# A change to a kernel

A Trainium2 kernel in raw Bass. Each change is traced through the code before it is run; then its result is given, and at the end why.

## The inputs

From the reference program:

~~~python
kernel_name = 'mk_seq_postln_d2_jaxref_r8_128fe3'
~~~

The reference program's inputs, by name, type and shape:

~~~text
L0_attn_x: float32 [16, 256, 128]
L0_attn_Wqkv: float32 [128, 384]
L0_attn_Wproj: float32 [128, 128]
L0_attn_bproj: float32 [128]
L0_attn_q_scale: float32 [8]
L0_attn_k_scale: float32 [8]
L0_ffn_gate_w: float32 [16, 128]
L0_ffn_w1: float32 [16, 128, 512]
L0_ffn_w2: float32 [16, 512, 128]
L1_attn_Wq: float32 [128, 128]
L1_attn_Wk: float32 [128, 128]
L1_attn_Wv: float32 [128, 1024]
L1_attn_Wo: float32 [1024, 128]
L1_ffn_cn_w1: float32 [128, 128]
L1_ffn_cn_b1: float32 [128]
L1_ffn_cn_w2: float32 [128, 64]
L1_ffn_cn_b2: float32 [64]
L1_ffn_cn_w3: float32 [64, 32]
L1_ffn_cn_b3: float32 [32]
L1_ffn_cn_w4: float32 [32, 1]
L1_ffn_cn_b4: float32 [1]
L1_ffn_gc_w1: float32 [128, 64]
L1_ffn_gc_b1: float32 [64]
L1_ffn_gc_w2: float32 [64, 32]
L1_ffn_gc_b2: float32 [32]
L1_ffn_gc_w3: float32 [32, 1]
L1_ffn_gc_b3: float32 [1]
L1_ffn_adaptive_range: float32 [1]
~~~

## The kernel

This version passes the check below. Parts that the changes do not touch are left out, as marked.

~~~python
from contextlib import ExitStack
import concourse.bass as bass
from concourse import mybir
FP32 = mybir.dt.float32
BF16 = mybir.dt.bfloat16
I32 = mybir.dt.int32
U32 = mybir.dt.uint32
ALU = mybir.AluOpType
ACT = mybir.ActivationFunctionType
AX = mybir.AxisListType
P = 128
B, N, C = 16, 256, 128
NB = N // P
T = B * N
H, HD = 16, 8
DV = 64
PAIRS = H // 2
QUADS = H // 4
EPS_LN = 1e-5
EPS_RMS = 1e-8
SCALE = HD ** -0.5
E, FF = 16, 512
CAP = int(1.25 * T / E)
CAP += CAP % 2
SLOTS = E * CAP
FC = FF // P
class Steps:
    def __init__(self, eng, sem, per_batch):
        self.eng, self.sem, self.per_batch = eng, sem, per_batch
# ... lines 30 to 32 left out
    def did(self, ins):
        ins.then_inc(self.sem, 1)
        self.n += 1
    def wait(self):
        self.eng.wait_ge(self.sem, self.base + self.n)
    def end(self):
        assert self.n == self.per_batch, (self.n, self.per_batch)
def at_least(eng, sem, value):
    if not isinstance(value, int) or value > 0:
        eng.wait_ge(sem, value)
# ... lines 43 to 57 left out
def real(b):
    return not isinstance(b, int) or 0 <= b < B
def unrolled(step, ahead, behind):
    for b in range(-ahead, B + behind):
        step(b, b // 2, b % 2)
Q_PARTS = (0, 1, 2, 0, 1, 0)
K_PARTS = (0, 0, 0, 1, 1, 2)
SLOT_LOADS = 2 * len(Q_PARTS)
RINGS = 3
P_RING = 4
# ... lines 68 to 74 left out
GUESS = float(0x5F3759DF)
def constants(nc, k, gate_w, q_scale, k_scale):
    with ExitStack() as ctx:
        sb = lambda name, shape, dt: ctx.enter_context(nc.sbuf_tensor(name, shape, dt))
        sem = lambda name: ctx.enter_context(nc.semaphore(name))
# ... lines 80 to 85 left out
        gps = ctx.enter_context(nc.psum_tensor("gate_ps", [P, E], FP32))
        filled, cut, loaded = sem("filled"), sem("cut"), sem("loaded")
# ... lines 88 to 143 left out
def l0_layer(nc, k, x, Wqkv, Wproj, bproj, w1, w2, x1_d, disp_d):
    SC = 4 * N
    CHUNKS = QUADS * NB
    RING = 4
    VW = 2 * HD
    VQ = 8 * VW + VW
    G2 = NB * H * 2
    def v_first(j):
        return VQ * j - VW * (j % 2)
    with ExitStack() as ctx:
        sb = lambda name, shape, dt: ctx.enter_context(nc.sbuf_tensor("l0_" + name, shape, dt))
        pb = lambda name, shape, dt: ctx.enter_context(nc.psum_tensor("l0_" + name, shape, dt))
        sem = lambda name: ctx.enter_context(nc.semaphore("l0_" + name))
        two = range(2)
# ... lines 158 to 176 left out
        o_sb = sb("o_sb", [P, 2 * N], FP32)
        rden = sb("rden", [P, NB * H], FP32)
        att = sb("att", [P, NB * C], FP32)
        attT = sb("attT", [P, N], FP32)
# ... lines 181 to 221 left out
        NORM, SPLIT, ATT, LN, POW, GATE, RANK = 17 + 2 * NB, 2, 2, 1 + 2 * NB + NB, 2, 6, 14
        CONTEXT_AT, GATES_AT = 1, 4
        STATS = 1 + 2 * NB
        V_OUT = NB
        W_IN = 16 * (1 + 2 * 4)
        ring_full = lambda b: (b // RINGS + 1) * 16 * SLOT_LOADS
        def rows(dram, b):
            return dram[b * N:(b + 1) * N, :].rearrange("(j p) c -> p j c", p=P)
# ... lines 230 to 241 left out
            def step(b, hb, p):
                o = 1 - p
                if real(b + 3):
                    at_least(sp, xT_ps, b + 2)
                    sp.dma_start(xin[o][:, :, :], rows(x, b + 3)).then_inc(x_in[o], 16)
                if real(b):
                    if real(b - 2):
                        sp.wait_ge(ln_step, (b - 2) * LN + 1)
                    sp.dma_start(xr[p][:, :, :], rows(x, b)).then_inc(xr_in[p], 16)
                early_loads(b)
                if real(b + 2):
                    i = (b + 2) % RINGS
                    if b + 2 < RINGS:
                        sp.wait_ge(cleared, 2 * RINGS)
                    else:
                        sp.wait_ge(scores_ps, (b + 3 - RINGS) * CHUNKS)
                    sp.wait_ge(hi_sb, b + 3)
                    load_slots(sp, 0, parts[p], q_ring[i], k_ring[i], stacks_in[i])
                    sp.wait_ge(split_step, (b + 3) * SPLIT)
                    load_slots(sp, 1, parts[p], q_ring[i], k_ring[i], stacks_in[i])
                    sp.wait_ge(lo_sb, b + 3)
                    load_slots(sp, 2, parts[p], q_ring[i], k_ring[i], stacks_in[i])
                if real(b - 1):
                    sp.wait_ge(ln_step, b * LN)
                    sp.dma_start(rows(x1_d, b - 1), x1[o][:, :, :]).then_inc(x1_out[o], 16)
# ... lines 267 to 285 left out
            def context(b, p, c):
                j, kb = divmod(c, NB)
                t, u = divmod(j, 2)
                if c == 0:
                    if b == 0:
                        pe.wait_ge(v_ones, 4)
                    at_least(pe, o_out, b)
                    pe.wait_ge(v_sb, (b + 1) * V_OUT)
                pe.wait_ge(probs_sb, b * CHUNKS + c + 1)
                for g in range(4):
                    f = v_first(j) + 32 * g
                    last = pe.matmul(ps_o[32 * g:32 * g + 32, t * N:(t + 1) * N], vpad[p][:, kb, f:f + 32],
                                     probs[c % RING][:, g * N:(g + 1) * N],
                                     start=u == 0 and kb == 0, stop=u == 1 and kb == NB - 1)
                last.then_inc(pv_done, 1)
# ... lines 301 to 395 left out
            def step(b, hb, p):
                o = 1 - p
                for c in range(CHUNKS):
                    if c == 0 and real(b + 2):
                        act.wait_ge(xT_ps, b + 3)
                        at_least(act, v_ps, b + 1)
                        act.activation(xT[p][:, :], ps_a[0][:, 0:N], ACT.Copy).then_inc(xT_sb, 1)
                    if c == 0 and real(b - 1):
                        act.wait_ge(pv_done, b * CHUNKS)
                        at_least(act, oT_ps, b - 1)
                        act.activation(o_sb[:, :], ps_o[:, :], ACT.Copy).then_inc(o_out, 1)
                    if c == 1 and real(b + 2):
                        act.wait_ge(qk_ps, b + 3)
                        if real(b + 1):
                            act.wait_ge(norm_step, (b + 1) * NORM + 1)
                        for j in range(NB):
                            act.activation(sq[:, j, :], ps_a[j][:, 0:2 * C], ACT.Square).then_inc(sq_sb, 1)
                    if c == CONTEXT_AT + 1 and real(b - 1):
                        act.wait_ge(attT_ps, b)
                        at_least(act, proj_ps, b - 1)
                        act.activation(attT[:, :], ps_b[:, 0:N], ACT.Copy).then_inc(attT_sb, 1)
                    if c == GATES_AT and real(b - 2):
                        act.wait_ge(x1T_ps, b - 1)
                        at_least(act, logit_ps, b - 2)
                        act.activation(x1T[:, :], ps_b[:, 0:N], ACT.Copy).then_inc(x1T_sb, 1)
                    if c == 6 and real(b + 2):
                        act.wait_ge(qkT_ps, b + 3)
                        if real(b):
                            act.wait_ge(stacks_in[b % RINGS], ring_full(b))
                        act.activation(parts[p][:, 0, :], ps_a[0][:, :], ACT.Copy).then_inc(hi_sb, 1)
                    if c < CHUNKS - 1 and real(b):
                        exponentials(b, c + 1)
                    if c == CHUNKS - 1 and real(b + 1):
                        exponentials(b + 1, 0)
                    if c == CHUNKS - 1 and real(b - 2):
                        act.wait_ge(gate_step, (b - 2) * GATE + 2)
                        if real(b - 3):
                            act.wait_ge(rank_step, (b - 2) * RANK)
                        act.activation(ex[:, :, :], below[:, :, :], ACT.Exp).then_inc(exp_sb, 1)
                    if c == CHUNKS - 1 and real(b + 1):
                        if b == -1:
                            act.wait_ge(v_ones, 4)
                        act.wait_ge(v_ps, b + 2)
                        at_least(act, pv_done, b * CHUNKS)
                        for j in range(NB):
                            dst = vpad[o][:, j, :].rearrange("p (q g w) -> p q g w", q=QUADS, w=VW)
                            act.activation(dst[:, :, 0:8:2, 0:HD],
                                           ps_a[1][:, j * C:(j + 1) * C].rearrange("p (q g w) -> p q g w", q=QUADS, w=HD),
                                           ACT.Copy).then_inc(v_sb, 1)
            unrolled(step, 2, 2)
        @block.vector
        def _(dve):
# ... lines 448 to 540 left out
            def step(b, hb, p):
                o = 1 - p
                if real(b - 1):
                    s = attn.batch(b - 1)
                    dve.wait_ge(oT_ps, b)
                    ctxs = ps_b[:, :].rearrange("p (n w) -> p n w", w=VW)
                    s.did(dve.reciprocal(rden[:, :], ctxs[:, :, HD]))
                    s.wait()
                    at_least(dve, attT_ps, b - 1)
                    s.did(dve.tensor_tensor(att[:, :].rearrange("p (n w) -> p n w", w=HD), ctxs[:, :, 0:HD],
                                            over(rden[:, :], HD), ALU.mult))
                    s.end()
                if real(b + 2):
# ... lines 554 to 624 left out
            def step(b, hb, p):
                o = 1 - p
                if real(b):
                    if b == 0:
                        pool.wait_ge(w_in, W_IN)
                    pool.wait_ge(xr_in[p], (hb + 1) * 16)
                    pool.tensor_tensor(xr[p][:, :, :], xr[p][:, :, :],
                                       b_proj[:, :].unsqueeze(1).broadcast_to([P, NB, C]), ALU.add).then_inc(xr_step, 1)
                if real(b - 1):
                    at_least(pool, ln_step, (b - 1) * LN + STATS)
                    pool.tensor_scalar(veps[:, :], mv[:, :, 1], EPS_LN, None, ALU.add).then_inc(pow_step, 1)
                    pool.wait_ge(pow_step, (b - 1) * POW + 1)
                    pool.tensor_tensor(rstd[:, :], veps[:, :], k["minus_half"][:, 0:NB], ALU.pow).then_inc(pow_step, 1)
                if real(b + 2):
                    pool.wait_ge(split_step, (b + 3) * SPLIT)
                    pool.tensor_tensor(parts[p][:, 2, :], rest[:, :], parts[p][:, 1, :], ALU.subtract).then_inc(lo_sb, 1)
                if real(b - 2):
                    if b == 2:
                        pool.wait_ge(disp_zero, 16 * (SLOTS // (5 * P)))
                    at_least(pool, rank_step, (b - 1) * RANK)
                    for j in range(NB):
                        pool.indirect_dma_start(out=disp_d, out_offset=bass.IndirectOffsetOnAxis(ap=sidx[p][:, j:j + 1], axis=0),
                                                in_=x1[p][:, j, :], in_offset=None).then_inc(sent[p], 16)
# ... lines 648 to 664 left out
def load_second_layer(pool, k, a, cleared, loaded):
    load = lambda dst, src: pool.dma_start(dst, src).then_inc(loaded, 16)
    column, repeated = (lambda v: v.unsqueeze(1)), (lambda v: v[None, :].broadcast_to([P, 1]))
    (w1, w2, w3, w4), (b1, b2, b3, b4) = k["cn_w"], k["cn_b"]
# ... lines 669 to 699 left out
def experts(nc, k, a, disp_d, eout_d):
    TILES = [(t, min(P, CAP - t)) for t in range(0, CAP, P)]
    FULL = CAP // P
    with ExitStack() as ctx:
        sb = lambda name, shape, dt: ctx.enter_context(nc.sbuf_tensor("ex_" + name, shape, dt))
        pb = lambda name, shape, dt: ctx.enter_context(nc.psum_tensor("ex_" + name, shape, dt))
        sem = lambda name: ctx.enter_context(nc.semaphore("ex_" + name))
        two = range(2)
# ... lines 708 to 719 left out
        W = len(w1_sb)
        w1, w2 = a["L0_ffn_w1"], a["L0_ffn_w2"]
        real = lambda e: not isinstance(e, int) or 0 <= e < E
        def expert(dram, e):
            return dram[e] if isinstance(e, int) else dram[bass.ds(e, 1)].rearrange("a b c -> (a b) c")
# ... lines 725 to 729 left out
        LOADS = 16 * len(list(tiles(disp_d, 0, xe[0])))
# ... lines 731 to 733 left out
            def step(e, he, q):
                p = q % 2
                if real(e + 3):
                    wait_apart(sp, k, (xeT_ps, e + 2))
                    for dram, sbuf in tiles(disp_d, e + 3, xe[1 - p]):
                        sp.dma_start(sbuf, dram).then_inc(xe_in[1 - p], 16)
                if real(e):
                    wait_apart(sp, k, (y_sb, (e + 1) * len(ye_parts)))
                    for dram, sbuf in tiles(eout_d, e, ye[p]):
                        sp.dma_start(dram, sbuf).then_inc(ye_out[p], 16)
                if real(e) and real(e + W):
                    wait_apart(sp, k, (y_ps, e + 1))
                    sp.dma_start(w1_sb[q][:, :], expert(w1, e + W)).then_inc(w_in[q], 16)
                    sp.dma_start(w2_sb[q][:, :, :], expert(w2, e + W).rearrange("(f p) c -> p f c", p=P)).then_inc(w_in[q], 16)
# ... lines 748 to 752 left out
            def step(e, he, q):
                p, o = q % 2, 1 - q % 2
                half = lambda d: (he * W + q + d) // 2 if isinstance(he, int) else he * (W // 2) + (q + d) // 2
                if real(e + 1):
                    qn = (q + 1) % W
                    pe.wait_ge(w_in[qn], ((he + (q + 1) // W) + 1) * 32)
                    pe.wait_ge(xeT_sb, e + 2)
                    for f in range(FC):
                        if f % 2 == 0:
                            at_least(pe, h_sb, (e + 1) * 2 - 1 + f // 2)
                        last = pe.matmul(ps_h[f // 2][:, f % 2, 0:CAP], w1_sb[qn][:, f * P:(f + 1) * P], xeT[o][:, :],
                                         start=True, stop=True)
                        if f % 2:
                            last.then_inc(h_ps, 1)
                if real(e + 2):
                    pe.wait_ge(xe_in[p], (half(2) + 1) * LOADS)
                    at_least(pe, xeT_sb, e + 2)
                    for t, n in TILES:
                        last = pe.transpose(ps_x[:, t:t + n], xe[p][0:n, t // P, :], k["ident"][0:n, 0:n])
                    last.then_inc(xeT_ps, 1)
                if real(e):
                    pe.wait_ge(h_sb, (e + 1) * 2)
                    at_least(pe, y_sb, (e - 1) * len(ye_parts))
                    for t, n in TILES:
                        for f in range(FC):
                            last = pe.matmul(ps_y[p][0:n, t // P * C:(t // P + 1) * C], hT[p][:, f, t:t + n],
                                             w2_sb[q][:, f, :], start=f == 0, stop=f == FC - 1)
                    last.then_inc(y_ps, 1)
            pipelined(pe, step, 2, 0, E, W, first=2)
        @block.scalar
        def _(act):
            def step(e, he, q):
                o = 1 - q % 2
                if real(e + 1):
                    for i in two:
                        act.wait_ge(h_ps, (e + 1) * 2 + i + 1)
                        at_least(act, y_ps, e)
                        act.activation(hT[o][:, 2 * i:2 * i + 2, :], ps_h[i][:, :, 0:CAP], ACT.Gelu_apprx_tanh).then_inc(h_sb, 1)
            pipelined(act, step, 2, 0, E, W, first=1)
# ... lines 792 to 800 left out
            def step(e, he, q):
                p = q % 2
                half = lambda d: (he * W + q + d) // 2 if isinstance(he, int) else he * (W // 2) + (q + d) // 2
                if real(e + 2):
                    dve.wait_ge(xeT_ps, e + 3)
                    at_least(dve, h_ps, (e + 1) * 2)
                    dve.tensor_copy(xeT[p][:, :], ps_x[:, 0:CAP]).then_inc(xeT_sb, 1)
                if real(e):
                    dve.wait_ge(y_ps, e + 1)
                    at_least(dve, ye_out[p], LOADS * half(0))
                    for r, c in ye_parts:
                        dve.tensor_copy(ye[p][r, c, :], ps_y[p][r, c.start * C:c.stop * C].rearrange("p (t c) -> p t c", c=C))\
                           .then_inc(y_sb, 1)
            pipelined(dve, step, 2, 0, E, W, first=2)
def l1_layer(nc, k, rden_d, x1_d, eout_d):
    PRE = 8
    with ExitStack() as ctx:
        sb = lambda name, shape, dt: ctx.enter_context(nc.sbuf_tensor("l1_" + name, shape, dt))
        pb = lambda name, shape, dt: ctx.enter_context(nc.psum_tensor("l1_" + name, shape, dt))
        sem = lambda name: ctx.enter_context(nc.semaphore("l1_" + name))
        two = range(2)
        w_qk_in, w_v, w_o, sums = k["w_qk_in"], k["w_v"], k["w_o"], k["sums"]
        w_qk = sb("w_qk", [P, 2 * C], FP32)
        index = sb("index", [P, NB], U32)
        eg = [sb(f"eg{i}", [P, NB, C], FP32) for i in two]
        xa = [sb(f"xa{i}", [P, NB, C], FP32) for i in two]
        y2 = sb("y2", [P, NB, C], FP32)
        x2 = [sb(f"x2_{i}", [P, NB, C], FP32) for i in range(X2_RING)]
        xT = [sb(f"xT{i}", [P, N], FP32) for i in two]
        stats2, stats3 = sb("stats2", [P, NB, 6], FP32), sb("stats3", [P, NB, 6], FP32)
        mv2, mv3 = sb("mv2", [P, NB, 2], FP32), sb("mv3", [P, NB, 2], FP32)
        veps2, veps3 = sb("veps2", [P, NB], FP32), sb("veps3", [P, NB], FP32)
        rstd2, rstd3 = sb("rstd2", [P, NB], FP32), sb("rstd3", [P, NB], FP32)
        parts = [sb(f"parts{i}", [P, 3, 2 * N], BF16) for i in two]
        rest = sb("rest", [P, 2 * N], FP32)
        q_ring, k_ring = k["q_ring"], k["k_ring"]
        values = [sb(f"values{i}", [P, NB, H * DV], FP32) for i in two]
        neg_max = sb("neg_max", [P, 3, 2, 2, 4], BF16)
        max_rows = [sb(f"max_rows{i}", [8, N], BF16) for i in two]
        probs = [sb(f"probs{i}", [P, 2, 2 * N], FP32) for i in range(P_RING)]
        ctxs = [sb(f"ctx{i}", [P, PAIRS, N], FP32) for i in two]
        rden = sb("rden", [P, N], FP32)
        rrep = sb("rrep", [P, 2, QUADS, N], FP32)
        y3 = sb("y3", [P, NB, C], FP32)
        by_key = pb("by_key", [P, 2, 512], FP32)
        by_query = pb("by_query", [P, 2, 512], FP32)
        ps_c = pb("ps_c", [P, 2, N], FP32)
        ps_v = pb("ps_v", [P, 512], FP32)
        ps_d = pb("ps_d", [P, 512], FP32)
        ps_m = pb("ps_m", [P, 512], FP32)
        w_turned = sem("w_turned")
        index_set, fetched, xa_in = sem("index_set"), [sem(f"fetched{i}") for i in two], [sem(f"xa_in{i}") for i in two]
        x2_step, pow2, pow3, x3_step = (sem(n) for n in ("x2_step", "pow2", "pow3", "x3_step"))
        xT_ps, xT_sb, qk_ps, hi_sb, split_step, lo_sb = (sem(n) for n in ("xT_ps", "xT_sb", "qk_ps", "hi_sb", "split_step", "lo_sb"))
        stacks_in = [sem(f"stacks_in{i}") for i in range(RINGS)]
        v_ps, v_sb = sem("v_ps"), sem("v_sb")
        query_ps, max_done, combined, rows_ps, rows_sb = (sem(n) for n in ("query_ps", "max_done", "combined", "rows_ps", "rows_sb"))
        rows_in = [sem(f"rows_in{i}") for i in two]
        key_ps, p_sb, masked, ctx_ps, ctx_sb, sum_ps = (sem(n) for n in ("key_ps", "p_sb", "masked", "ctx_ps", "ctx_sb", "sum_ps"))
        rden_sb, rden_out, rrep_in, divided, wo_ps = (sem(n) for n in ("rden_sb", "rden_out", "rrep_in", "divided", "wo_ps"))
        block = ctx.enter_context(nc.Block())
        turned = ps_m[0:8, :].bitcast(BF16)[:, 0:N]
        X2, X3, SPLIT, POW, V_OUT = 4 * NB, 1 + 3 * NB, 2, 2, 2 * NB
        ring_full = lambda b: (b // RINGS + 1) * 16 * SLOT_LOADS
        def rows(dram, b):
            return dram[b * N:(b + 1) * N, :].rearrange("(j p) c -> p j c", p=P)
        def steps(step):
            for b in range(-4, B + 2):
                step(b)
        @block.sync
        def _(sp):
            def rows_to_stack(b, half):
                sp.wait_ge(rows_sb, b * 2 + half + 1)
                for u in two:
                    row = 64 * u + 63
                    sp.dma_start(q_ring[b % RINGS][row:row + 1, 4 * half:4 * half + 4, :],
                                 max_rows[half][4 * u:4 * u + 4, :]).then_inc(rows_in[half], 16)
            def step(b):
                if real(b - 1):
                    sp.wait_ge(rden_sb, b)
                    sp.dma_start(rden_d, rden[:, :]).then_inc(rden_out, 16)
                    sp.wait_ge(rden_out, b * 16)
                    at_least(sp, divided, (b - 1) * QUADS)
                    src = rden_d.rearrange("(u e r) n -> u e r n", u=2, e=2)
                    for u in two:
                        sp.dma_start(rrep[u * DV:(u + 1) * DV, :, :, :],
                                     src[u, :, 0:QUADS, :].unsqueeze(0).broadcast_to([DV, 2, QUADS, N])).then_inc(rrep_in, 16)
                if real(b + 4):
                    at_least(sp, x2_step, (b + 2) * X2 + NB)
                    sp.dma_start(xa[b % 2][:, :, :], rows(x1_d, b + 4)).then_inc(xa_in[b % 2], 16)
                if real(b + 2):
                    i = (b + 2) % RINGS
                    at_least(sp, key_ps, (b + 3 - RINGS) * PRE)
                    sp.wait_ge(hi_sb, b + 3)
                    load_slots(sp, 0, parts[b % 2], q_ring[i], k_ring[i], stacks_in[i])
                    sp.wait_ge(split_step, (b + 3) * SPLIT)
                    load_slots(sp, 1, parts[b % 2], q_ring[i], k_ring[i], stacks_in[i])
                    sp.wait_ge(lo_sb, b + 3)
                    load_slots(sp, 2, parts[b % 2], q_ring[i], k_ring[i], stacks_in[i])
                if real(b + 1):
                    rows_to_stack(b + 1, 0)
                    rows_to_stack(b + 1, 1)
            steps(step)
        @block.tensor
        def _(pe):
            ident, ident_bf = k["ident"], k["ident_bf"]
            pe.wait_ge(w_turned, 1)
            def x_by_channel(b):
                if real(b):
                    pe.wait_ge(x2_step, (b + 1) * X2)
                    at_least(pe, rows_sb, b * 2 - 2)
                    for j in range(NB):
                        last = pe.transpose(ps_m[:, j * P:(j + 1) * P], x2[b % X2_RING][:, j, :], ident[:, :])
                    last.then_inc(xT_ps, 1)
            def queries_keys(b):
                if real(b):
                    pe.wait_ge(xT_sb, b + 1)
                    for s in two:
                        last = pe.matmul(ps_m[:, s * N:(s + 1) * N], w_qk[:, s * C:(s + 1) * C], xT[b % 2][:, :],
                                         start=True, stop=True)
                    last.then_inc(qk_ps, 1)
            def values_of(b, n):
                if real(b):
                    j, half = divmod(n, 2)
                    if n == 0:
                        at_least(pe, x3_step, (b - 3) * X3 + 1)
                    else:
                        pe.wait_ge(v_sb, b * V_OUT + n)
                    pe.matmul(ps_v[:, :], xT[b % 2][:, j * P:(j + 1) * P],
                              w_v[:, half * 512:(half + 1) * 512], start=True, stop=True).then_inc(v_ps, 1)
            def scores_by_query(b, c):
                if real(b):
                    i = b % RINGS
                    if c == 0:
                        pe.wait_ge(stacks_in[i], ring_full(b))
                    at_least(pe, max_done, b * PRE + c)
                    for u in two:
                        r = slice(64 * u, 64 * u + 64)
                        pe.matmul(by_query[0:64, u, P:3 * P], ident_bf[r, r], k["corner"][r, :],
                                  start=True, stop=False, skip_group_check=True)
                    for u in two:
                        r = slice(64 - 64 * u, 128 - 64 * u)
                        later = by_query[64:128, u, P:3 * P].rearrange("p (a k) -> p a k", k=P)[:, :, 64:P]
                        pe.matmul(later, ident_bf[r, r], k["corner"][r, :].rearrange("p (a k) -> p a k", k=P)[:, :, 0:64],
                                  start=True, stop=False, skip_group_check=True)
                    for u in two:
                        r = slice(64 * u, 64 * u + 63)
                        pe.matmul(by_query[:, u, 0:2 * P], q_ring[i][r, c, P:N], k_ring[i][r, c, :],
                                  start=False, stop=False, skip_group_check=True)
                    for u in two:
                        r = slice(64 * u, 64 * u + 63)
                        last = pe.matmul(by_query[:, u, 2 * P:3 * P], q_ring[i][r, c, 0:P], k_ring[i][r, c, 0:P],
                                         start=False, stop=True, skip_group_check=True)
                    last.then_inc(query_ps, 1)
            def maxima_by_head(b, half):
                if real(b):
                    pe.wait_ge(combined, b * 2 + half + 1)
                    if half == 0:
                        if real(b + 1):
                            pe.wait_ge(split_step, (b + 1) * SPLIT + 1)
                        else:
                            pe.wait_ge(split_step, b * SPLIT + 1)
                    else:
                        pe.wait_ge(rows_sb, b * 2 + 1)
                    for j, a in enumerate((2, 0)):
                        last = pe.transpose(turned[:, j * P:(j + 1) * P],
                                            neg_max[:, a, half, :, :].rearrange("p u h -> p (u h)"), ident_bf[:, :])
                    last.then_inc(rows_ps, 1)
            def scores_by_key(b, c):
                if real(b):
                    i = b % RINGS
                    if c % 4 == 0:
                        pe.wait_ge(rows_in[c // 4], (b + 1) * 32)
                    at_least(pe, p_sb, b * PRE + c)
                    for u in two:
                        r = slice(64 * u, 64 * u + 64)
                        pe.matmul(by_key[:, u, 0:N], k_ring[i][r, c, 0:P], q_ring[i][r, c, :], start=True, stop=True)
                    for u in two:
                        r = slice(64 * u, 64 * u + 64)
                        last = pe.matmul(by_key[:, u, N:N + P], k_ring[i][r, c, P:N], q_ring[i][r, c, P:N],
                                         start=True, stop=True)
                    last.then_inc(key_ps, 1)
            def context(b, c):
                if real(b):
                    if c == 0:
                        pe.wait_ge(v_sb, (b + 1) * V_OUT)
                    if c % 2 == 0:
                        at_least(pe, ctx_sb, b * QUADS + c // 2)
                    pe.wait_ge(masked, b * PRE + c + 1)
                    pr = probs[c % P_RING]
                    for kb, first, q0 in ((0, 0, 0), (1, N, P)):
                        for u in two:
                            h = PRE * u + c
                            last = pe.matmul(ps_c[u * DV:(u + 1) * DV, c % 2, q0:N],
                                             values[b % 2][:, kb, h * DV:(h + 1) * DV],
                                             pr[:, u, first:first + N - q0], start=kb == 0, stop=kb == 1)
                    if c % 2:
                        last.then_inc(ctx_ps, 1)
            def denominators(b, j):
                if real(b):
                    if j == 0:
                        at_least(pe, rden_sb, b)
                    for kb, first, q0 in ((0, 0, 0), (1, N, P)):
                        for g in range(4):
                            u, e = divmod(g, 2)
                            last = pe.matmul(ps_d[32 * g:32 * g + 32, q0:N], sums[:, j, :],
                                             probs[(2 * j + e) % P_RING][:, u, first:first + N - q0],
                                             start=j == 0 and kb == 0, stop=j == QUADS - 1 and kb == 1)
                    last.then_inc(sum_ps, 1)
            def project(b, j):
                if real(b):
                    if j == 0:
                        pe.wait_ge(divided, (b + 1) * QUADS)
                        pe.wait_ge(v_sb, min(b + 3, B) * V_OUT)
                    for i in range(PAIRS):
                        last = pe.matmul(ps_v[:, j * C:(j + 1) * C], ctxs[b % 2][:, i, j * P:(j + 1) * P], w_o[:, i, :],
                                         start=i == 0, stop=i == PAIRS - 1)
                    if j == NB - 1:
                        last.then_inc(wo_ps, 1)
            def step(b):
                x_by_channel(b + 2)
                scores_by_key(b, 2)
                context(b, 0)
                scores_by_query(b + 1, 1)
                scores_by_key(b, 3)
                context(b, 1)
                denominators(b, 0)
                queries_keys(b + 2)
                scores_by_query(b + 1, 2)
                scores_by_key(b, 4)
                context(b, 2)
                values_of(b + 1, 0)
                scores_by_query(b + 1, 3)
                scores_by_key(b, 5)
                context(b, 3)
                denominators(b, 1)
                values_of(b + 1, 1)
                scores_by_query(b + 1, 4)
                scores_by_key(b, 6)
                context(b, 4)
                maxima_by_head(b + 1, 0)
                values_of(b + 1, 2)
                scores_by_query(b + 1, 5)
                scores_by_key(b, 7)
                context(b, 5)
                denominators(b, 2)
                values_of(b + 1, 3)
                scores_by_query(b + 1, 6)
                scores_by_key(b + 1, 0)
                context(b, 6)
                project(b - 1, 0)
                scores_by_query(b + 1, 7)
                scores_by_key(b + 1, 1)
                context(b, 7)
                denominators(b, 3)
                project(b - 1, 1)
                maxima_by_head(b + 1, 1)
                scores_by_query(b + 2, 0)
            steps(step)
        @block.scalar
        def _(act):
            def exponential(b, c):
                if real(b):
                    act.wait_ge(key_ps, b * PRE + c + 1)
                    at_least(act, sum_ps, b * QUADS + c // 2 - P_RING // 2 + 1)
                    act.activation(probs[c % P_RING][:, :, 0:N + P], by_key[:, :, 0:N + P], ACT.Exp, scale=SCALE).then_inc(p_sb, 1)
            def x_out(b):
                if real(b):
                    act.wait_ge(xT_ps, b + 1)
                    at_least(act, v_ps, (b - 1) * V_OUT)
                    act.activation(xT[b % 2][:, :], ps_m[:, 0:N], ACT.Copy).then_inc(xT_sb, 1)
            def high_part(b):
                if real(b):
                    act.wait_ge(qk_ps, b + 1)
                    if real(b - 2):
                        act.wait_ge(stacks_in[(b - 2) % RINGS], ring_full(b - 2))
                    act.activation(parts[b % 2][:, 0, :], ps_m[:, :], ACT.Copy).then_inc(hi_sb, 1)
            def values_out(b, n):
                if real(b):
                    j, half = divmod(n, 2)
                    act.wait_ge(v_ps, b * V_OUT + n + 1)
                    if n == 0:
                        at_least(act, ctx_ps, (b - 1) * QUADS)
                    act.activation(values[b % 2][:, j, half * 512:(half + 1) * 512], ps_v[:, :], ACT.Copy).then_inc(v_sb, 1)
            def context_out(b, j):
                if real(b):
                    act.wait_ge(ctx_ps, b * QUADS + j + 1)
                    at_least(act, wo_ps, b - 1)
                    act.activation(ctxs[b % 2][:, 2 * j:2 * j + 2, :], ps_c[:, :, :], ACT.Copy).then_inc(ctx_sb, 1)
            def maxima_out(b, half):
                if real(b):
                    act.wait_ge(rows_ps, b * 2 + half + 1)
                    at_least(act, rows_in[half], b * 32)
                    act.activation(max_rows[half][:, :], turned, ACT.Copy).then_inc(rows_sb, 1)
            def step(b):
                x_out(b + 2)
                exponential(b, 2)
                exponential(b, 3)
                context_out(b, 0)
                high_part(b + 2)
                exponential(b, 4)
                values_out(b + 1, 0)
                exponential(b, 5)
                context_out(b, 1)
                values_out(b + 1, 1)
                exponential(b, 6)
                maxima_out(b + 1, 0)
                values_out(b + 1, 2)
                exponential(b, 7)
                context_out(b, 2)
                values_out(b + 1, 3)
                exponential(b + 1, 0)
                exponential(b + 1, 1)
                context_out(b, 3)
                maxima_out(b + 1, 1)
            steps(step)
        @block.vector
        def _(dve):
            dve.tensor_copy(w_qk[:, :].rearrange("p (s r c h) -> p (s r) c h", s=2, r=2, h=8),
                            w_qk_in[:, :].rearrange("p (s r h c) -> p (s r) c h", s=2, r=2, c=HD)).then_inc(w_turned, 1)
            added, layer3, split = Steps(dve, x2_step, X2), Steps(dve, x3_step, X3), Steps(dve, split_step, SPLIT)
            def statistics(s, y, stats, mv, pow_sem, b):
                s.wait()
                for j in range(NB):
                    s.did(dve.bn_stats(stats[:, j, :], y[:, j, :]))
                s.wait()
                at_least(dve, pow_sem, b * POW)
                for j in range(NB):
                    s.did(dve.bn_aggr(mv[:, j, :], stats[:, j, :]))
            def normalise(s, y, mv, rstd, pow_sem, b, out):
                dve.wait_ge(pow_sem, (b + 1) * POW)
                for j in range(NB):
                    s.did(dve.tensor_scalar(out[:, j, :], y[:, j, :], mv[:, j, 0:1], rstd[:, j:j + 1], ALU.subtract, ALU.mult))
                s.end()
            def add_expert(b):
                if real(b):
                    s = added.batch(b)
                    at_least(dve, x2_step, b * X2)
                    dve.wait_ge(xa_in[b % 2], (b // 2 + 1) * 16)
                    dve.wait_ge(fetched[b % 2], (b // 2 + 1) * 16 * NB)
                    for j in range(NB):
                        col = b * NB + j
                        s.did(dve.scalar_tensor_tensor(y2[:, j, :], eg[b % 2][:, j, :], k["weight"][:, col:col + 1],
                                                       xa[b % 2][:, j, :], ALU.mult, ALU.add))
                    statistics(s, y2, stats2, mv2, pow2, b)
            def second_input(b):
                if real(b):
                    at_least(dve, xT_ps, b - X2_RING + 1)
                    normalise(added, y2, mv2, rstd2, pow2, b, x2[b % X2_RING])
            def add_attention(b):
                if real(b):
                    s = layer3.batch(b)
                    at_least(dve, x3_step, b * X3)
                    dve.wait_ge(wo_ps, b + 1)
                    s.did(dve.tensor_tensor(y3[:, :, :], ps_v[:, 0:N].rearrange("p (j c) -> p j c", j=NB),
                                            x2[b % X2_RING][:, :, :], ALU.add))
                    statistics(s, y3, stats3, mv3, pow3, b)
            def third_input(b):
                if real(b):
                    normalise(layer3, y3, mv3, rstd3, pow3, b, k["x3"][:, b * NB:(b + 1) * NB, :])
            def maxima(b, c):
                if real(b):
                    half, h = divmod(c, 4)
                    dve.wait_ge(query_ps, b * PRE + c + 1)
                    if h == 0:
                        at_least(dve, rows_ps, (b - 1) * 2 + half + 1)
                    dve.tensor_reduce(neg_max[:, :, half, :, h].rearrange("p a u -> p u a"),
                                      by_query[:, :, 0:3 * P].rearrange("p u (a q) -> p u a q", a=3),
                                      AX.X, ALU.max, negate=True).then_inc(max_done, 1)
                    if h == 3:
                        dve.wait_ge(max_done, b * PRE + c + 1)
                        dve.tensor_tensor(neg_max[:, 0, half, :, :], neg_max[:, 0, half, :, :], neg_max[:, 1, half, :, :],
                                          ALU.min).then_inc(combined, 1)
            def reciprocals(b):
                if real(b):
                    dve.wait_ge(sum_ps, (b + 1) * QUADS)
                    at_least(dve, rden_out, b * 16)
                    dve.reciprocal(rden[:, :], ps_d[:, 0:N]).then_inc(rden_sb, 1)
            def divide(b, j):
                if real(b):
                    dve.wait_ge(ctx_sb, b * QUADS + j + 1)
                    dve.wait_ge(rrep_in, (b + 1) * 32)
                    dve.tensor_tensor(ctxs[b % 2][:, 2 * j:2 * j + 2, :], ctxs[b % 2][:, 2 * j:2 * j + 2, :],
                                      rrep[:, :, j, :], ALU.mult).then_inc(divided, 1)
            def lower_parts(b):
                if real(b):
                    s = split.batch(b)
                    dve.wait_ge(hi_sb, b + 1)
                    at_least(dve, lo_sb, b)
                    s.did(dve.tensor_tensor(rest[:, :], ps_m[:, :], parts[b % 2][:, 0, :], ALU.subtract))
                    s.wait()
                    s.did(dve.tensor_copy(parts[b % 2][:, 1, :], rest[:, :]))
                    s.end()
            def step(b):
                reciprocals(b - 1)
                add_attention(b - 2)
                maxima(b + 1, 1)
                add_expert(b + 3)
                maxima(b + 1, 2)
                third_input(b - 2)
                lower_parts(b + 2)
                maxima(b + 1, 3)
                second_input(b + 3)
                maxima(b + 1, 4)
                divide(b - 1, 0)
                divide(b - 1, 1)
                maxima(b + 1, 5)
                divide(b - 1, 2)
                divide(b - 1, 3)
                maxima(b + 1, 6)
                maxima(b + 1, 7)
                maxima(b + 2, 0)
            steps(step)
        @block.gpsimd
        def _(pool):
            def root(pow_sem, step_sem, done, mv, veps, rstd, b):
                if real(b):
                    pool.wait_ge(step_sem, done)
                    pool.tensor_scalar(veps[:, :], mv[:, :, 1], EPS_LN, None, ALU.add).then_inc(pow_sem, 1)
                    pool.wait_ge(pow_sem, b * POW + 1)
                    pool.tensor_tensor(rstd[:, :], veps[:, :], k["minus_half"][:, 0:NB], ALU.pow).then_inc(pow_sem, 1)
            def mask(b, c):
                if real(b):
                    pool.wait_ge(p_sb, b * PRE + c + 1)
                    corners = probs[c % P_RING][:, :, :].rearrange("p u (a q) -> p (u a) q", q=N)[:, :, 0:P]
                    pool.affine_select(out=corners, in_=corners, compare_op=ALU.is_ge, fill=0.0, base=0,
                                       pattern=[[0, 4], [1, P]], channel_multiplier=-1).then_inc(masked, 1)
            def gather(b):
                if real(b):
                    at_least(pool, x2_step, (b - 2) * X2 + NB)
                    at_least(pool, fetched[1 - b % 2], 16 * NB * ((b + 1) // 2))
                    pool.tensor_copy(index[:, :], k["fetch"][:, b * NB:(b + 1) * NB]).then_inc(index_set, 1)
                    pool.wait_ge(index_set, b + 1)
                    for j in range(NB):
                        pool.indirect_dma_start(out=eg[b % 2][:, j, :], out_offset=None, in_=eout_d,
                                                in_offset=bass.IndirectOffsetOnAxis(ap=index[:, j:j + 1], axis=0))\
                            .then_inc(fetched[b % 2], 16)
            def low_part(b):
                if real(b):
                    pool.wait_ge(split_step, (b + 1) * SPLIT)
                    pool.tensor_tensor(parts[b % 2][:, 2, :], rest[:, :], parts[b % 2][:, 1, :], ALU.subtract).then_inc(lo_sb, 1)
            def step(b):
                mask(b, 2)
                root(pow3, x3_step, (b - 2) * X3 + 1 + 2 * NB, mv3, veps3, rstd3, b - 2)
                mask(b, 3)
                root(pow2, x2_step, (b + 3) * X2 + 3 * NB, mv2, veps2, rstd2, b + 3)
                mask(b, 4)
                low_part(b + 2)
                mask(b, 5)
                gather(b + 4)
                mask(b, 6)
                mask(b, 7)
                mask(b + 1, 0)
                mask(b + 1, 1)
            steps(step)
def coupling_layer(nc, k, out, debug=None):
    CYCLES, HALVES, GROUPS, GB = 3, 2, 4, 4
    W = GB * P
    HB = GROUPS * GB
    BATCHES = HB // NB
    F2, F3 = C // 2, C // 4
    Q = C // 4
    with ExitStack() as ctx:
        sb = lambda name, shape, dt: ctx.enter_context(nc.sbuf_tensor("cn_" + name, shape, dt))
        pb = lambda name, shape, dt: ctx.enter_context(nc.psum_tensor("cn_" + name, shape, dt))
        sem = lambda name: ctx.enter_context(nc.semaphore("cn_" + name))
        two = range(2)
        x3 = k["x3"]
        cur = sb("cur", [P, HALVES * HB, C], FP32)
        (w1, w2, w3, w4), (b1, b2, b3, b4) = k["cn_w"], k["cn_b"]
        (g1, g2, g3), (gb1, gb2, gb3), spread = k["gc_w"], k["gc_b"], k["spread"]
        g3_rep = sb("g3_rep", [F3, P], FP32)
        spread_g, spread_t = sb("spread_g", [P, 1], FP32), sb("spread_t", [P, 1], FP32)
        xT = [sb(f"xT{i}", [P, W], FP32) for i in two]
        h1 = [sb(f"h1_{i}", [P, W], FP32) for i in range(GROUPS)]
        h2 = [sb(f"h2_{i}", [P, W], FP32) for i in two]
# ... lines 1277 to 1300 left out
        STAT = 3
        BY_ACT = 7
        SETUP = 5
        G = 3
# ... lines 1305 to 1315 left out
        def _(pe):
            def turn(n, s, src, g):
                at_least(pe, moved, (n - 2) * GROUPS + g + 1)
                at_least(pe, xT_sb, n * GROUPS + g - 1)
                for j in range(GB):
                    last = pe.transpose(ps_t[g % 2][:, j * P:(j + 1) * P], src[:, s * HB + g * GB + j, :], k["ident"][:, :])
                last.then_inc(t_ps, 1)
            def layer1(n, g):
# ... lines 1324 to 1348 left out
            def global_net(s):
# ... lines 1350 to 1356 left out
                pe.matmul(ps_z[:, 0:BATCHES], g3_rep[:, :], gh2[:, :], start=True, stop=True).then_inc(g_ps, 1)
            def run(n, s, src, before=True):
                if before:
                    layer2(n - 1, 1)
                turn(n, s, src, 0)
                turn(n, s, src, 1)
                if before:
                    layer3(n - 1)
                layer1(n, 0)
                turn(n, s, src, 2)
                if before:
                    layer4(n - 1)
                layer1(n, 1)
                turn(n, s, src, 3)
                layer1(n, 2)
                layer2(n, 0)
# ... lines 1373 to 1451 left out
        def _(dve):
# ... lines 1453 to 1480 left out
            def quarters(t, b):
                return t[:, b, :].rearrange("p (q w) -> p q w", w=Q)
            def move(n, s, src, g):
                in_place = src is cur
                aside_step = (n - 2) * GROUPS + g
                if in_place:
                    at_least(dve, moved, n * GROUPS + g - 1)
                for j in range(GB):
                    t = s * HB + g * GB + j
                    b = g * GB + j
                    x = quarters(src, t)
                    to = aside[g % 2][:, j, :, :] if in_place else quarters(cur, t)[:, 0:4:3, :]
                    last = dve.scalar_tensor_tensor(to, x[:, 2:0:-1, :], coupling[:, b:b + 1], x[:, 0:4:3, :], ALU.mult, ALU.add)
# ... lines 1494 to 1496 left out
                for j in range(GB):
                    t = s * HB + g * GB + j
                    b = g * GB + j
                    x = quarters(src, t)
                    last = dve.scalar_tensor_tensor(quarters(cur, t)[:, 1:3, :], x[:, 3::-3, :], minus_coupling[:, b:b + 1],
                                                    x[:, 1:3, :], ALU.mult, ALU.add)
# ... lines 1503 to 1517 left out
                dve.wait_ge(moved_last, group + 1)
                for j in range(group * GB, (group + 1) * GB):
                    last = dve.bn_stats(stats[:, j, :], y[:, j, :])
                s.did(last)
                s.wait()
                for j in range(group * GB, (group + 1) * GB):
                    last = dve.bn_aggr(mv[:, j, :], stats[:, j, :])
                s.did(last)
                s.wait()
                s.did(dve.tensor_scalar(veps[:, blocks], mv[:, blocks, 1], EPS_LN, None, ALU.add))
                s.end()
            def shifts(group):
                blocks = slice(group * GB, (group + 1) * GB)
                dve.wait_ge(root_set, group + 1)
                dve.scalar_tensor_tensor(shift[:, blocks], mv[:, blocks, 0], -1.0, rstd[:, blocks], ALU.mult, ALU.mult)\
                   .then_inc(shift_set, 1)
            def norm(group):
                dve.wait_ge(root_set, group + 1)
                for j in range(group * GB, (group + 1) * GB):
                    last = dve.tensor_scalar(result[:, j, :], y[:, j, :], mv[:, j, 0:1], rstd[:, j:j + 1],
                                             ALU.subtract, ALU.mult)
                last.then_inc(normed[group], 1)
            for s in two:
                for g in range(GROUPS):
                    sums(s, g)
                if s == 1:
                    couple(0, 0)
                    for g in range(GROUPS):
                        move(0, 0, x3, g)
                global_part(s)
            for n in range(1, HALVES * (CYCLES - 1)):
                couple(n, n % 2)
                for g in range(GROUPS):
                    move(n, n % 2, x3 if n < HALVES else cur, g)
            for s in two:
                n = HALVES * (CYCLES - 1) + s
                couple(n, s)
                for g in range(GROUPS):
                    move_last(n, s, g)
                    statistics(s * GROUPS + g)
                    if s * GROUPS + g > 0:
                        shifts(s * GROUPS + g - 1)
            for group in range(BY_ACT, HALVES * GROUPS):
                norm(group)
        @block.gpsimd
        def _(pool):
            def put_back(n, s, g):
                pool.wait_ge(middle_moved, (n - 2) * GROUPS + g + 1)
                blocks = slice(s * HB + g * GB, s * HB + (g + 1) * GB)
                pool.tensor_copy(cur[:, blocks, :].rearrange("p b (q w) -> p b q w", w=Q)[:, :, 0:4:3, :],
                                 aside[g % 2][:, :, :, :]).then_inc(moved, 1)
            def add(s, g):
                blocks = slice(s * HB + g * GB, s * HB + (g + 1) * GB)
                pool.wait_ge(moved, (HALVES * (CYCLES - 2) + s) * GROUPS + g + 1)
                pool.tensor_tensor(y[:, blocks, :], x3[:, blocks, :], cur[:, blocks, :], ALU.add).then_inc(added, 1)
            for n in range(HALVES, HALVES * (CYCLES - 1)):
                for g in range(GROUPS):
                    put_back(n, n % 2, g)
                if n >= HALVES * (CYCLES - 2):
                    for g in range(GROUPS):
                        add(n % 2, g)
            for group in range(HALVES * GROUPS):
                blocks = slice(group * GB, (group + 1) * GB)
                pool.wait_ge(stat_step, (group + 1) * STAT)
                pool.tensor_tensor(rstd[:, blocks], veps[:, blocks], k["minus_half"][:, 0:GB], ALU.pow).then_inc(root_set, 1)
def program(nc, a, out, debug=None):
    x = a["L0_attn_x"].rearrange("b n c -> (b n) c")
    scratch = lambda name, shape, dt: nc.dram_tensor(name, shape, dt, kind="Internal").ap()
    x1_d = scratch("x1_d", [T, C], FP32) if not debug else debug["x1"]
    disp_d = scratch("disp_d", [SLOTS + T, C], FP32)
    eout_d = scratch("eout_d", [SLOTS, C], FP32) if not debug else debug["eout"]
    rden_d = scratch("rden_d", [P, N], FP32)
    with ExitStack() as ctx:
        sb = lambda name, shape, dt: ctx.enter_context(nc.sbuf_tensor(name, shape, dt))
        k = {
            "ident": sb("ident", [P, P], FP32), "ident_bf": sb("ident_bf", [P, P], BF16),
            "tri_bf": sb("tri_bf", [P, P], BF16), "ones_bf": sb("ones_bf", [P, P], BF16),
            "ones": sb("ones", [P, P], FP32), "corner": sb("corner", [P, 2 * P], BF16),
            "zeros": sb("zeros", [P, 5 * C], FP32), "minus_half": sb("minus_half", [P, 4], FP32),
            "backwards": sb("backwards", [P, E], FP32), "gate_T": sb("gate_T", [P, E], FP32),
            "slots_before": sb("slots_before", [P, E], FP32), "slots_end": sb("slots_end", [P, E], FP32),
            "dump": sb("dump", [P, NB], FP32), "qks": sb("qks", [P, HD], FP32),
            "minus_bound": sb("minus_bound", [P, 1], FP32),
            "w1": [sb(f"w1_{i}", [P, FF], FP32) for i in range(4)],
            "w2": [sb(f"w2_{i}", [P, FC, C], FP32) for i in range(4)],
            "w_in": [ctx.enter_context(nc.semaphore(f"expert_in{i}")) for i in range(4)],
            "constants_set": ctx.enter_context(nc.semaphore("constants_set")),
            "fetch": sb("fetch", [P, T // P], U32), "weight": sb("weight", [P, T // P], FP32),
            "q_ring": [sb(f"q_ring{i}", [P, H // 2, N], BF16) for i in range(RINGS)],
            "k_ring": [sb(f"k_ring{i}", [P, H // 2, N], BF16) for i in range(RINGS)],
            **second_layer_weights(sb),
            "x3": sb("x3", [P, T // P, C], FP32),
        }
        constants(nc, k, a["L0_ffn_gate_w"], a["L0_attn_q_scale"], a["L0_attn_k_scale"])
        l0_layer(nc, k, x, a["L0_attn_Wqkv"], a["L0_attn_Wproj"], a["L0_attn_bproj"],
                 a["L0_ffn_w1"], a["L0_ffn_w2"], x1_d, disp_d)
        experts(nc, k, a, disp_d, eout_d)
        l1_layer(nc, k, rden_d, x1_d, eout_d)
        coupling_layer(nc, k, out, debug)
_INS = ['L0_attn_x', 'L0_attn_Wqkv', 'L0_attn_Wproj', 'L0_attn_bproj',
        'L0_attn_q_scale', 'L0_attn_k_scale', 'L0_ffn_gate_w', 'L0_ffn_w1',
        'L0_ffn_w2', 'L1_attn_Wq', 'L1_attn_Wk', 'L1_attn_Wv',
        'L1_attn_Wo', 'L1_ffn_cn_w1', 'L1_ffn_cn_b1', 'L1_ffn_cn_w2',
        'L1_ffn_cn_b2', 'L1_ffn_cn_w3', 'L1_ffn_cn_b3', 'L1_ffn_cn_w4',
        'L1_ffn_cn_b4', 'L1_ffn_gc_w1', 'L1_ffn_gc_b1', 'L1_ffn_gc_w2',
        'L1_ffn_gc_b2', 'L1_ffn_gc_w3', 'L1_ffn_gc_b3', 'L1_ffn_adaptive_range']
def kernel(**inputs):
    import numpy as np
    import concourse.bacc as bacc
    from concourse.bass_utils import run_bass_kernel_spmd
    nc = bacc.Bacc("TRN2", target_bir_lowering=False, num_devices=1)
    arrays, tensors = {}, {}
    for name in _INS:
        array = np.ascontiguousarray(inputs[name])
        arrays[f"in_{name}_dram"] = array
        tensors[name] = nc.dram_tensor(f"in_{name}_dram", array.shape, mybir.dt.from_np(array.dtype), kind="ExternalInput").ap()
    out = nc.dram_tensor("out_0_dram", (B, N, C), FP32, kind="ExternalOutput").ap()
    program(nc, tensors, out.rearrange("b n c -> (b n) c"))
    result = run_bass_kernel_spmd(nc, [arrays], core_ids=[0])
    return result.results[0]["out_0_dram"]
~~~

## The check

Each version is built for the chip and then run in the instruction-level simulator with its race detector on. The run must end, and the outputs must be finite and agree with the reference within bounds. A version can fail by a data race, a semaphore race, a deadlock, NaN or inf, wrong values, a read of memory that it has not written, or a refusal by the build. The simulator fills memory that was never written with NaN and refuses most reads of bytes that still belong to an earlier tile. The race detector takes semaphore waits and drains, with what follows from them, as order. Queue order serves between TensorE's matmuls and transposes, except in the row-tile case below; on another engine it does not order a compute instruction's write after an earlier compute instruction's read, whatever the distance. It also counts as data races, when nothing orders them, two engines on one PSUM bank and 32-partition quadrant, reads included; two matmuls from different row tiles of one tiling mode into one bank and quadrant; and two Pool instructions in which different Q7 cores both read or both write the same 16 partitions, the cores being counted from each operand's start partition. A wait on an engine's compute instruction covers its earlier compute instructions. Most reads of SBUF or PSUM bytes last written under another tensor's name are refused, padding included.

## Change 1, to the kernel above

~~~diff
--- before.py
+++ after.py
@@ -878,10 +878,10 @@
             def step(b):
                 if real(b - 1):
                     sp.wait_ge(rden_sb, b)
-                    sp.dma_start(rden_d, rden[:, :]).then_inc(rden_out, 16)
+                    sp.dma_start(rden_d[b % 2], rden[:, :]).then_inc(rden_out, 16)
                     sp.wait_ge(rden_out, b * 16)
                     at_least(sp, divided, (b - 1) * QUADS)
-                    src = rden_d.rearrange("(u e r) n -> u e r n", u=2, e=2)
+                    src = rden_d[b % 2].rearrange("(u e r) n -> u e r n", u=2, e=2)
                     for u in two:
                         sp.dma_start(rrep[u * DV:(u + 1) * DV, :, :, :],
                                      src[u, :, 0:QUADS, :].unsqueeze(0).broadcast_to([DV, 2, QUADS, N])).then_inc(rrep_in, 16)
@@ -1048,11 +1048,14 @@
                 scores_by_query(b + 1, 6)
                 scores_by_key(b + 1, 0)
                 context(b, 6)
-                project(b - 1, 0)
+                if b != B - 1:
+                    project(b - 1, 0)
                 scores_by_query(b + 1, 7)
                 scores_by_key(b + 1, 1)
                 context(b, 7)
                 denominators(b, 3)
+                if b == B - 1:
+                    project(b - 1, 0)
                 project(b - 1, 1)
                 maxima_by_head(b + 1, 1)
                 scores_by_query(b + 2, 0)
@@ -1192,7 +1195,8 @@
                     s.did(dve.tensor_copy(parts[b % 2][:, 1, :], rest[:, :]))
                     s.end()
             def step(b):
-                reciprocals(b - 1)
+                if b != B:
+                    reciprocals(b - 1)
                 add_attention(b - 2)
                 maxima(b + 1, 1)
                 add_expert(b + 3)
@@ -1202,6 +1206,8 @@
                 maxima(b + 1, 3)
                 second_input(b + 3)
                 maxima(b + 1, 4)
+                if b == B - 1:
+                    reciprocals(b)
                 divide(b - 1, 0)
                 divide(b - 1, 1)
                 maxima(b + 1, 5)
@@ -1586,7 +1592,7 @@
     x1_d = scratch("x1_d", [T, C], FP32) if not debug else debug["x1"]
     disp_d = scratch("disp_d", [SLOTS + T, C], FP32)
     eout_d = scratch("eout_d", [SLOTS, C], FP32) if not debug else debug["eout"]
-    rden_d = scratch("rden_d", [P, N], FP32)
+    rden_d = scratch("rden_d", [2, P, N], FP32)
     with ExitStack() as ctx:
         sb = lambda name, shape, dt: ctx.enter_context(nc.sbuf_tensor(name, shape, dt))
         k = {
~~~

### Trace

1. The hunks, in order.
- SP `step`: the DRAM write and the `src` view use `rden_d[b % 2]`. Semaphores `rden_sb`, `rden_out`, `divided` and `rrep_in` keep their counts.
- PE `step`: at b = 15 only, `project(14, 0)` moves from before `scores_by_query(16, 7)` to after `denominators(15, 3)`. It touches `ps_v`, `ctxs[0]`, `divided` and `v_sb`.
- DVE `step`: the call at b = 16, `reciprocals(15)`, is dropped.
- DVE `step`: `reciprocals(b)` is added at b = 15, ahead of `divide(14, 0)`. It touches `ps_d`, `rden`, `sum_ps`, `rden_out` and `rden_sb`.
- `program`: `rden_d` becomes `[2, P, N]`.

2. Shapes. `scratch` returns an `.ap()`, and an integer index on a DRAM AP drops its dim, as `expert` relies on with `dram[e]` followed by 2-D tile views. `rden_d[b % 2]` is [128, 256], equal to `rden[:, :]`. The rearrange with u=2, e=2 gives r=32, and `src[u, :, 0:QUADS, :]` is [2, 4, 256], broadcast to [64, 2, 4, 256]; `rrep[u*64:(u+1)*64]` has that shape. The DRAM growth is 128 KiB. No SBUF or PSUM is added.

3. Count of reciprocals. For b = 1..15 the opening call gives batches 0..14. At b = 15 the second call gives batch 15. At b = 16 it is skipped, and at b = 17 batch 16 is not real. `rden_sb` therefore ends at 16, which SP step 16 needs (`sp.wait_ge(rden_sb, b)`). Each batch occurs once, in order.

4. Count of projections. At b = 15, `project(14, 0)` and then `project(14, 1)` run; at b = 16, `b != B - 1` is true and `project(15, 0)` stands in its old place. `wo_ps` reaches 15 and then 16, as before.

5. Does DVE hang in `reciprocals(15)`? It waits `sum_ps >= 64`, the increment of `denominators(15, 3)` in PE step 15. With the old PE order, `project(14, 0)` would wait `divided >= 60` ahead of it, and those divides now follow the reciprocal. The move places the project after `denominators(15, 3)`, so that edge is gone. Other paths from PE step 15 back to DVE need checking.

6. PE up to `denominators(15, 3)`. The calls for batches 16 and 17 are empty. `denominators(15, 0)` waits `rden_sb >= 15`, met by `reciprocals(14)` at the top of DVE step 15, which itself needs `sum_ps >= 60` from PE step 14 and `rden_out >= 224`. `scores_by_key(15, 4)` waits `rows_in[1] >= 512`, from SP step 14. `context(15, 0)` waits `v_sb >= 64`, from ACT step 14. Later contexts wait `masked` and `ctx_sb`. None of these is a divide of batch 14.

7. ACT step 15. `exponential(15, c)` waits `key_ps` and `sum_ps >= 60 + c//2 - 1`: for c = 7 that is 62, from `denominators(15, 1)`. `context_out(15, j)` waits `ctx_ps` and `wo_ps >= 14`, the result of `project(13, 1)` in PE step 14. It does not require 15, so the delayed project does not hold it.

8. Pool step 15. Between `mask(15, 2)` and `mask(15, 3)` stands `root` for batch 13, waiting on x3_step after the batch's statistics. `add_attention(13)` comes in DVE step 15 ahead of the added call and waits `wo_ps >= 14`, already produced in PE step 14. `third_input(13)` waits for `pow3 >= 28`, which Pool reaches after `mask(15, 2)`; that mask needs only PE and ACT work. The root2, low part and gather calls are out of range. The bodies of `Steps.batch` are partly left out; its calls and their order are not altered.

9. SP. `reciprocals(15)` also waits `rden_out >= 15 * 16 = 240`. SP step 15 sends `rden` of batch 14 after `rden_sb >= 15`, before its `divided >= 56` wait. The value 56 comes from DVE step 14. The `rrep` loads then bring `rrep_in` to 480, which `divide(14, j)` needs. The path SP to DVE closes without a cycle, and afterwards PE gets `divided >= 60`.

10. `rden` in SBUF. Could the early reciprocal overwrite data the DMA still reads? The wait for 240 covers the full count of 15 DMAs, and SP waited 224 before starting the fifteenth, so it is complete. The Trainium skill's page on DMA states that only the full increment means all data has landed. The same wait also orders the two DVE writes of `rden` through SP.

11. `rden_d` in DRAM. SP step 16 may write while step 15's `rrep` loads still run, since `rden_sb` = 16 no longer implies that batch 14 was divided. Step 15 reads slot 1 and step 16 writes slot 0, so they are disjoint. Slot 0 was read in step 14 for batch 13, bringing `rrep_in` to 448; `divide(13, j)` waited for 448, and SP step 15 waited `divided >= 56`. Those reads are finished before step 16. First trips: step 1 writes slot 1 and step 2 slot 0; step 3 rewrites slot 1 after step 2's `divided >= 4`, which follows `rrep_in >= 32`. Middle trip b = 8: slot 0, read in step 6 (`rrep_in` 192), is covered by step 7's `divided >= 24`. Every read follows `rden_out >= b * 16` for the same slot.

12. `rrep`. Step 16's loads overwrite it only after `at_least(sp, divided, 60)`, that is all four divides of batch 14. Increments of those loads cannot meet the 480 wait early, for the same reason. Likewise the 256th unit of `rden_out` needs `rden_sb >= 16`, which follows DVE's wait for 240.

13. PSUM. `ps_d`: `sum_ps >= 64` is the last denominator, and no later matmul in this layer writes that bank. `denominators(15, 0)` overwrote it only after `rden_sb >= 15`. `ps_v`: `project(14, 0)` overwrites columns that `add_attention(13)` read; `divided >= 60` comes from DVE instructions behind that read and covers it. `v_sb >= min(17, 16) * 4 = 64` covers ACT's reads. `add_attention(14)` in DVE step 16 waits `wo_ps >= 15` and precedes `divide(15)`, which gates `project(15)`.

14. `ctxs`. The delayed project reads `ctxs[0]`; `context_out(16)` does not exist. Batch 15's outputs go to `ctxs[1]` after `wo_ps >= 14`, so `project(13)` has ended its reads. `divide(15)` works on `ctxs[1]` in step 16 after `rrep_in >= 512`, with the reciprocals of batch 15 loaded. The values are unchanged.

15. Operands: DVE reciprocal from PSUM fp32 to SBUF fp32 is the same instruction as before. The DMAs change only their DRAM address.

16. Weighing. No cycle, uncovered overwrite or changed value emerges. The riskiest new access is SP's step-16 write to `rden_d[0]` before batch 14 is divided; it is closed by the slot parity and step 15's `at_least(sp, divided, (b - 1) * QUADS)`. The risky new wait, `sum_ps >= 64` ahead of the divides, is closed by the `if b == B - 1:` placement of `project(b - 1, 0)`. A pass is expected.

Verdict before the run: it passes the check (chance of passing: 94 in 100).

### Result

The version passed the check. It also gave the right result on a Trainium2 chip.

## Why change 1 passed

A near version failed with a data race:

~~~text
RaceCondition: Single-core race (core 0)
WRITE(rden_d) without proper synchronization with prior op READ(rden_d) that updates l1_rrep_in to 464, but this WRITE only waited on l1_rrep_in >= 448. Both are SDMA packets (numbered per (queue, engine) ring, over the whole run, in the order their producers registered them): prior is packets on HWDGE queue of SP (qSPDynamicHW) engines 0,1,2,3,4,5,6,7,8,9,10,11,12,13,14,15 (#663 on engine 0); current is packets on HWDGE queue of SP (qSPDynamicHW) engines 0,1,2,3,4,5,6,7,8,9,10,11,12,13,14,15 (#665 on engine 0): the two DMAs spray these bytes over their engines differently (or the simulator do [cut]
[cut]
~~~

From that version to this one:

~~~diff
--- before.py
+++ after.py
@@ -879,8 +879,8 @@
                 if real(b - 1):
                     sp.wait_ge(rden_sb, b)
-                    sp.dma_start(rden_d, rden[:, :]).then_inc(rden_out, 16)
+                    sp.dma_start(rden_d[b % 2], rden[:, :]).then_inc(rden_out, 16)
                     sp.wait_ge(rden_out, b * 16)
                     at_least(sp, divided, (b - 1) * QUADS)
-                    src = rden_d.rearrange("(u e r) n -> u e r n", u=2, e=2)
+                    src = rden_d[b % 2].rearrange("(u e r) n -> u e r n", u=2, e=2)
                     for u in two:
                         sp.dma_start(rrep[u * DV:(u + 1) * DV, :, :, :],
@@ -1593,5 +1593,5 @@
     disp_d = scratch("disp_d", [SLOTS + T, C], FP32)
     eout_d = scratch("eout_d", [SLOTS, C], FP32) if not debug else debug["eout"]
-    rden_d = scratch("rden_d", [P, N], FP32)
+    rden_d = scratch("rden_d", [2, P, N], FP32)
     with ExitStack() as ctx:
         sb = lambda name, shape, dt: ctx.enter_context(nc.sbuf_tensor(name, shape, dt))
~~~

At b = 15 `reciprocals(b)` now runs before `divide(14, 0)`. SP step 16's `sp.wait_ge(rden_sb, b)` can therefore be met while step 15's two `rrep` loads still read DRAM. `sp.dma_start(rden_d[b % 2], rden[:, :])` keeps them apart: step 15 reads slot 1 and step 16 writes slot 0. Slot 0's last readers, the loads of step 14, are covered by step 15's `at_least(sp, divided, (b - 1) * QUADS)`, value 56, since `divide(13, j)` waited `rrep_in` >= 448.

The near version has one `rden_d`. Its message fits exactly: 448 = 14 * 32 is what batch 13's divides waited for, and 464 is the first of step 15's two loads. The pair is likely that load and step 16's write. The message itself shows what is missing here: the two DMAs spray the bytes over their engines differently, and the write's wait for 448 does not cover the read's increment to 464. The DMA page agrees that nothing orders DMAs across engines and that only a completion semaphore does.

In the kernel before the change, `reciprocals(15)` stood behind `divide(14, 3)` in DVE order, whose wait for 480 covered those loads.

The other danger is a cycle: `sum_ps` >= 64 before the divides that give `divided` >= 60. It is avoided by issuing `project(14, 0)` after `denominators(15, 3)`. That hang with the old PE order is not run.

The trace in hindsight. The forecast was right, and step 11 decided it: it found that `rden_sb` = 16 no longer implies batch 14 was divided, and closed the overlap by slot parity and `divided` >= 56. The near version's 464 against 448 confirms exactly that overlap. Steps 5 to 9 closed the deadlock question; recounted, 64, 62, 56, 240 and 480 all hold. Step 8 leaned on the partly left-out `Steps.batch`, and the passing run settles that doubt for the simulator. The chip run gave the right result, which shows no harm there but does not by itself prove the ordering.

To carry over. When a producer is moved ahead of the consumer whose wait also covered DMA reads of a scratch buffer, check which completion count the next write of that buffer still inherits, and whether alternate slots plus an older wait cover it.
